# A change to a kernel

A Trainium2 kernel in raw Bass. Each change is traced through the code before it is run; then its result is given, and at the end why.

## The inputs

From the reference program:

~~~python
kernel_name = 'mk_conv_attn_hybrid_d2_conv_nchw128_1196d4'
~~~

The reference program's inputs, by name, type and shape:

~~~text
x: float32 [4, 128, 64, 64]
L0_conv_w_reduce: float32 [32, 128]
L0_conv_b_reduce: float32 [32]
L0_conv_w_span: float32 [392, 32]
L0_conv_b_span: float32 [392]
L1_attn_w_qkv: float32 [384, 128]
L1_attn_w_proj: float32 [128, 128]
L1_attn_b_proj: float32 [128]
L1_ffn_sigma: float32 [16]
L1_ffn_phi: float32 [4096, 16]
L1_ffn_M_u: float32 [4, 3, 128, 128]
L1_ffn_M_phi_plus: float32 [4, 16, 128, 128]
L1_ffn_M_phi_minus: float32 [4, 16, 128, 128]
L1_ffn_log_weights: float32 [4]
L1_ffn_gumbel: float32 [4]
~~~

## The kernel

This version passes the check below. Parts that the changes do not touch are left out, as marked.

~~~python
from contextlib import ExitStack
import concourse.bass as bass
from concourse import mybir
F32 = mybir.dt.float32
F16 = mybir.dt.float16
ALU = mybir.AluOpType
ACT = mybir.ActivationFunctionType
AX = mybir.AxisListType
P = 128
B = 4
IMG = 64
T = IMG * IMG
CH = 512
NCH = T // CH
ROWS = CH // IMG
KS = 7
DIL = 2
PAD = 6
GC = 8
CG = P // GC
CR = 32
TAPS = KS * KS
PW = IMG + 2 * PAD
POOL_TAPS = 4
PE_TAPS = KS - POOL_TAPS
PROD_ROWS = 4
# ... lines 27 to 32 left out
HEADS = 4
HD = P // HEADS
WIN = 64
NW = CH // WIN
NPAIR = NW // 2
NEG = -10000.0
NK = 16
NE = 4
AR = 3
HALF = T // 2
NBLK = HALF // P
NGRP = HALF // CH
PH_SCALE = 4096.0
U_SCALE = 256.0
HC = CH // 2
LINE = P + HALF
# ... lines 49 to 53 left out
def program(nc, x, w_reduce, b_reduce, w_span, b_span, w_qkv, w_proj, b_proj,
# ... lines 55 to 59 left out
    with top:
        def sb(name, shape, dt=F32, on=top):
            return on.enter_context(nc.sbuf_tensor(name, shape, dt))
        def ps(name, shape, on):
            return on.enter_context(nc.psum_tensor(name, shape, F32))
        def sem(name):
            return top.enter_context(nc.semaphore(name))
        X = sb("X", [P, B, T])
        weights = sb("weights", [P, 8, P])
        ident = weights[:, 0]
# ... lines 70 to 73 left out
        wqkvT = weights[:, 3:6]
        wprojT = weights[:, 6]
        bproj = sb("bproj", [P, 1])
# ... lines 77 to 267 left out
        with st1:
# ... lines 269 to 325 left out
            with nc.Block() as block:
# ... lines 327 to 360 left out
                def _(pe):
                    pe.sem_inc(summed, SUMMED)
                    pe.wait_ge(cw_in, 160)
                    for t in range(4):
                        last = nc.tensor.transpose(taps_ps[0:3 * CR, 0, t * 98:(t + 1) * 98],
# ... lines 366 to 420 left out
                def _(act):
# ... lines 422 to 425 left out
                    act.wait_ge(x_in, 16 * B)
                    act.wait_ge(wr_scaled, 1)
                    for b in range(B):
                        if b:
                            act.wait_ge(mul, KS + b * NCH * TAPS)
                        nc.scalar.activation(xpad[:, PAD:PAD + IMG, PAD:PAD + IMG],
                                             X[:, b].rearrange("p (h w) -> p h w", w=IMG), ACT.Identity,
                                             bias=dstat[:, 4, b:b + 1], scale=dstat[:, 2, b:b + 1]).then_inc(xpad_ready, 1)
# ... lines 434 to 438 left out
                def _(dve):
                    dve.sem_inc(mul, KS)
                    dve.sem_inc(x_added, 1)
# ... lines 442 to 454 left out
                    nc.vector.tensor_scalar(bred_n[:], bred[:, 0:1], rnorm[:, 3:4], RED_SCALE, ALU.mult,
                                            ALU.mult).then_inc(wr_scaled, 1)
# ... lines 457 to 464 left out
                    nc.vector.tensor_reduce(span_m[0:1, 1:2], taps_ps[0:1, 3, 0:KROWS], AX.X, ALU.max).then_inc(span_max, 1)
# ... lines 466 to 469 left out
                    link(nc.vector.tensor_scalar(span_m[:, 2:3], span_m[:, 2:3], 1.0 / (RED_SCALE * SPAN_SCALE), None,
                                                 ALU.mult))
                    link(nc.vector.tensor_copy(ws_hi[:], ws32[:]))
                    dve.wait_ge(low_rows, 3)
                    link(nc.vector.scalar_tensor_tensor(out=ws16[:], in0=ws_hi[:], scalar=low_row[0:KROWS], in1=ws32[:],
                                                        op0=ALU.mult, op1=ALU.add))
                    for k in range(TAPS):
                        src = ws16[:].rearrange("p (g k) -> p g k", k=TAPS)[:, :, k:k + 1]
                        last = nc.vector.tensor_copy(tapw[:, k].rearrange("p (g c) -> p g c", c=CG),
                                                     src.to_broadcast([KROWS, GC, CG]))
                    last.then_inc(tap_ready, 1)
                    dve.wait_ge(x_in, 16 * B)
                    for b in range(B):
                        for c in range(NCH):
                            last = nc.vector.bn_stats(bn[:, b, c], X[:, b, c * CH:(c + 1) * CH])
                    link(last)
                    for b in range(B):
                        last = nc.vector.bn_aggr(cstat[:, b], bn[:, b])
                    link(last)
                    nc.vector.tensor_copy(dstat[:, 0], cstat[:, :, 0]).then_inc(gn_a, 1)
                    dve.wait_ge(gmean, 1)
                    link(nc.vector.tensor_copy(dstat[:, 1], taps_ps[:, 1, 0:B]))
                    link(nc.vector.tensor_tensor(dstat[:, 3], dstat[:, 0], dstat[:, 1], ALU.subtract))
                    link(nc.vector.tensor_tensor(dstat[:, 4], dstat[:, 3], dstat[:, 3], ALU.mult))
                    nc.vector.tensor_tensor(dstat[:, 2], dstat[:, 4], cstat[:, :, 1], ALU.add).then_inc(gn_b, 1)
                    dve.wait_ge(gvar, 1)
                    nc.vector.tensor_copy(dstat[:, 5], taps_ps[:, 2, 0:B]).then_inc(gn_b, 1)
                    dve.wait_ge(gstd, 1)
                    link(nc.vector.reciprocal(dstat[:, 2], dstat[:, 3]))
                    nc.vector.scalar_tensor_tensor(out=dstat[:, 4], in0=dstat[:, 1], scalar=-1.0, in1=dstat[:, 2],
                                                   op0=ALU.mult, op1=ALU.mult).then_inc(gnorm, 1)
                    def add_involution(g, b, c):
                        dve.wait_ge(summed, (g + 2) * SUMMED)
                        xv = X[:, b, bass.ts(c, CH)]
                        nc.vector.scalar_tensor_tensor(out=xv, in0=psI[:], scalar=span_m[:, 2:3], in1=xv, op0=ALU.mult,
                                                       op1=ALU.add).then_inc(x_added, 1)
                    def chunk(b, c, before):
                        g = b * NCH + c
                        for i in range(KS):
# ... lines 509 to 511 left out
                            for j in range(KS):
                                t = i * KS + j
                                if t == ADD_AT and before:
                                    add_involution(*before)
# ... lines 516 to 518 left out
                                dst = prod[:, i % PROD_ROWS, j] if j < POOL_TAPS else direct[:, i, j - POOL_TAPS]
                                at = (c * ROWS + i * DIL) * PW + j * DIL
                                shifted = bass.AP(xpad, at, [[PW * PW, P], [PW, ROWS], [1, IMG]])
                                nc.vector.tensor_tensor(dst, taps_ps[:, j].rearrange("p (r w) -> p r w", w=IMG), shifted,
                                                        ALU.mult).then_inc(mul, 1)
                    for b in range(B):
                        for c in range(NCH):
                            dve.wait_ge(red_hi, b * NCH + c + 1)
                            low = red[2 * CR:3 * CR, c * CH:(c + 1) * CH]
                            nc.vector.scalar_tensor_tensor(out=low, in0=taps_ps[2 * CR:3 * CR, c % KS],
                                                           scalar=bred_n[2 * CR:3 * CR], in1=low, op0=ALU.add,
                                                           op1=ALU.subtract).then_inc(red_ready, 1)
                        dve.wait_ge(xpad_ready, b + 1)
                        chunk(b, 0, (b * NCH - 1, b - 1, NCH - 1) if b else None)
                        with dve.Fori(1, NCH, 1) as c:
                            chunk(b, c, (b * NCH + c - 1, b, c - 1))
                    add_involution(B * NCH - 1, B - 1, NCH - 1)
        SHARED = B * T
        shared = sb("shared", [P, SHARED])
        stN = ExitStack()
        XN = sb("XN", [P, B, 2 + T], on=stN)
        mean_col = sb("mean_col", [P, NCH, NCH], on=stN)
        spread = sb("spread", [NCH, NCH, P], on=stN)
        def layer_norm(name):
            st = ExitStack()
            with st:
# ... lines 545 to 548 left out
                psV = ps(f"{name}_psV", [NCH, CH], st)
                psS = ps(f"{name}_psS", [P, 3, CH], st)
                mean_ready, centred, squared, summed = (sem(f"{name}_{s}") for s in ("mean", "centred", "squared", "summed"))
                rooted, inverted, spread_out, normed, pads = (sem(f"{name}_{s}") for s in ("rooted", "inverted", "spread", "normed", "pads"))
                with nc.Block() as block:
                    @block.gpsimd
                    def _(pool):
                        nc.gpsimd.memset(XN[:, :, 0:2], 0.0).then_inc(pads, 1)
# ... lines 557 to 565 left out
                    def _(pe):
                        pe.sem_inc(summed, 1)
                        pe.wait_ge(pads, 5)
                        pe.sem_inc(spread_out, 1)
                        with pe.Fori(0, B, 1) as b:
                            def mean(c):
# ... lines 572 to 575 left out
                                nc.tensor.matmul(psM[:, c % 3], averager[:], X[:, b, c * CH:(c + 1) * CH],
                                                 start=True, stop=True).then_inc(mean_ready, 1)
                            def var(c):
# ... lines 579 to 581 left out
                                nc.tensor.matmul(psV[:], mean_col[:, c], sq[:, c % 2], start=(c == 0),
# ... lines 583 to 590 left out
                            for c in range(NCH):
# ... lines 592 to 595 left out
                                nc.tensor.matmul(psS[:, c % 3], spread[:, c], rstd, start=True,
                                                 stop=True).then_inc(spread_out, 1)
                    @block.scalar
                    def _(act):
                        act.sem_inc(rooted, 1)
                        with act.Fori(0, B, 1) as b:
                            for c in range(NCH):
                                act.wait_ge(centred, 1 + b * NCH + c + 1)
                                act.wait_ge(summed, 1 + b * NCH + max(c - 1, 0))
                                nc.scalar.activation(sq[:, c % 2], XN[:, b, 2 + c * CH:2 + (c + 1) * CH],
# ... lines 606 to 608 left out
                            nc.scalar.activation(var_sb, psV[:], ACT.Sqrt, bias=eps_col[0:NCH]).then_inc(rooted, 1)
                    @block.vector
                    def _(dve):
                        dve.sem_inc(centred, 1)
                        dve.sem_inc(inverted, 1)
                        dve.sem_inc(normed, 1)
                        with dve.Fori(0, B, 1) as b:
                            for c in range(NCH):
                                dve.wait_ge(mean_ready, b * NCH + c + 1)
                                nc.vector.scalar_tensor_tensor(
                                    out=XN[:, b, 2 + c * CH:2 + (c + 1) * CH], in0=psM[:, c % 3], scalar=-1.0,
                                    in1=X[:, b, c * CH:(c + 1) * CH], op0=ALU.mult, op1=ALU.add).then_inc(centred, 1)
                            dve.wait_ge(rooted, 1 + b + 1)
                            dve.wait_ge(spread_out, 1 + b * NCH)
                            nc.vector.reciprocal(rstd, var_sb).then_inc(inverted, 1)
                            for c in range(NCH):
# ... lines 625 to 627 left out
                                v = XN[:, b, 2 + c * CH:2 + (c + 1) * CH]
                                nc.vector.tensor_tensor(v, psS[:, c % 3], v, ALU.mult).then_inc(normed, 1)
        layer_norm("ln1")
        st2 = ExitStack()
        with st2:
            used = [0]
            def carve(*dims):
                size = 1
                for d in dims:
                    size *= d
                a = used[0]
                used[0] += size
                assert used[0] <= SHARED
                names = "abcdef"[:len(dims)]
                spec = f"p ({' '.join(names)}) -> p {' '.join(names)}"
                return shared[:, a:a + size].rearrange(spec, **dict(zip(names, dims)))
            xs = carve(2, NW, 2, WIN)
            qs = carve(2, CH)
            ks = carve(2, CH)
            vs = carve(2, NW, P)
            pr = carve(2, NPAIR, HEADS, WIN)
            pT = carve(2, 2, NPAIR, P)
            at = carve(2, CH)
            keep_mask = carve(1, WIN)
            neg_mask = carve(1, WIN)
            red1 = sb("red1", [P, 2, 3, HEADS * NPAIR], on=st2)
            psS = ps("psS", [P, HEADS, CH], st2)
            psV = ps("psV", [P, 2, CH], st2)
            psO = ps("psO", [P, 2, CH], st2)
            chunk_in = sem("chunk_in")
            qk_mm = sem("qk_mm")
            q_out = sem("q_out")
            k_out = sem("k_out")
            v_mm = sem("v_mm")
            v_out = sem("v_out")
            v_zero = sem("v_zero")
            mask_fill = sem("mask_fill")
            s_mm = sem("s_mm")
            s_out = sem("s_out")
            masked = sem("masked")
            maxed = sem("maxed")
            shifted_ = sem("shifted_")
            exped = sem("exped")
            sumd = sem("sumd")
            recd = sem("recd")
            probs = sem("probs")
            pt_mm = sem("pt_mm")
            pt_out = sem("pt_out")
            o_mm = sem("o_mm")
# ... lines 677 to 686 stand in the diff
                    nc.gpsimd.memset(neg_mask[:], 0.0).then_inc(mask_fill, 1)
                    pool.wait_ge(mask_fill, 2)
                    for w in range(2):
                        half = slice(w * WIN, (w + 1) * WIN)
                        for m, v in ((keep_mask, 0.0), (neg_mask, NEG)):
                            nc.gpsimd.affine_select(out=m[half], in_=m[half], compare_op=ALU.is_ge, fill=v, base=0,
# ... lines 693 to 843 stand in the diff
        for A in range(NGRP):
            cuts = sorted({0, CH} | {HALF // 2 ** e - A * CH for e in range(NE) if 0 < HALF // 2 ** e - A * CH < CH})
            SEGS.append([(c0, c1, sum(HALF // 2 ** e > A * CH + c0 for e in range(NE))) for c0, c1 in zip(cuts, cuts[1:])])
        st3 = ExitStack()
        with st3:
            mu = sb("mu", [P, NE, AR, P], on=st3)
            psA = ps("psA3", [P, 3, CH], st3)
            psU = ps("psU3", [P, 3, 4, P], st3)
            mu_in = sem("mu_in")
            mu_ready = sem("mu_ready")
            ar_mm = sem("ar_mm")
            ar_out = sem("ar_out")
            ut_mm = sem("ut_mm")
            u_hi = sem("u_hi")
            u_lo = sem("u_lo")
            AG = 2 * NGRP
            UG = 2 * NBLK // 4
            with nc.Block() as block:
                @block.sync
                def _(sp):
                    sp.dma_start(mu[:], m_u.rearrange("i a d e -> d i a e")).then_inc(mu_in, 16)
                    sp.wait_ge(mu_in, 16)
                @block.tensor
                def _(pe):
                    pe.wait_ge(mu_ready, NE)
                    for b in range(B):
                        for t in range(AG):
                            par, A = t // NGRP, t % NGRP
                            pe.wait_ge(ar_out, b * AG + (t - 2 if t >= 3 else 0))
                            for si, (c0, c1, ne) in enumerate(SEGS[A]):
                                for a in range(AR):
                                    lo = 2 + 2 * (A * CH + c0) + par - a
                                    last = nc.tensor.matmul(psA[:, t % 3, c0:c1], mu[:, ne - 1, a],
                                                            XN[:, b, lo:lo + 2 * (c1 - c0) - 1:2],
                                                            start=(a == 0), stop=(a == AR - 1))
                            last.then_inc(ar_mm, 1)
                            for r in (2 * t, 2 * t + 1) if UG == 2 * AG else (t,):
                                pe.wait_ge(u_lo, b * UG + (r - 2 if r >= 3 else 0))
                                for j in range(4):
                                    rp, rb = (4 * r + j) // NBLK, (4 * r + j) % NBLK
                                    first = 2 + rp + 2 * P * rb
                                    last = nc.tensor.transpose(psU[:, r % 3, j], XN[:, b, first:first + 2 * P - 1:2], ident[:])
                                last.then_inc(ut_mm, 1)
                @block.scalar
                def _(act):
                    for b in range(B):
                        for r in range(UG):
                            rp, rb = 4 * r // NBLK, 4 * r % NBLK
                            act.wait_ge(ut_mm, b * UG + r + 1)
                            nc.scalar.activation(U[:, b, rp, rb:rb + 4, 0], psU[:, r % 3], ACT.Copy,
                                                 scale=U_SCALE).then_inc(u_hi, 1)
                @block.vector
                def _(dve):
                    dve.wait_ge(mu_in, 16)
                    nc.vector.tensor_scalar(mu[:, 0], mu[:, 0], gate[:, 0:1], None, ALU.mult).then_inc(mu_ready, 1)
                    for e in range(1, NE):
                        dve.wait_ge(mu_ready, e)
                        nc.vector.scalar_tensor_tensor(out=mu[:, e], in0=mu[:, e], scalar=gate[:, e:e + 1],
                                                       in1=mu[:, e - 1], op0=ALU.mult, op1=ALU.add).then_inc(mu_ready, 1)
                    for b in range(B):
                        for t in range(AG):
# ... lines 905 to 907 left out
                            xv = X[:, b, lo:lo + 2 * CH - 1:2]
                            nc.vector.tensor_tensor(xv, psA[:, t % 3], xv, ALU.add).then_inc(ar_out, 1)
                            for r in (2 * t, 2 * t + 1) if UG == 2 * AG else (t,):
                                rp, rb = 4 * r // NBLK, 4 * r % NBLK
                                dve.wait_ge(u_hi, b * UG + r + 1)
                                nc.vector.scalar_tensor_tensor(out=U[:, b, rp, rb:rb + 4, 1], in0=psU[:, r % 3],
                                                               scalar=U_SCALE, in1=U[:, b, rp, rb:rb + 4, 0],
                                                               op0=ALU.mult, op1=ALU.subtract).then_inc(u_lo, 1)
        stN.close()
        st4 = ExitStack()
        with st4:
# ... lines 919 to 921 left out
            HB = HC // P
# ... lines 923 to 952 left out
            PASSES = B // 2
# ... lines 954 to 963 left out
            V_TMP = (NGRP - 1) * HC
            def w_no(n):
                return n // KINDS * (KINDS - 1) + max(n % KINDS - 1, 0)
            def differences(eng, ops, b, slot, tmp, step, ready, done):
                n = done
                for par in range(2):
# ... lines 970 to 973 left out
                    half = tmp[:, 0:V_TMP].rearrange("p (g i c) -> p g i c", g=NGRP - 1, i=HB)
                    whole = tmp[:, 0:CH].rearrange("p (n c) -> p n c", c=P)
                    both = tmp[:, CH:CH + HC].rearrange("p (n c) -> p n c", c=P)
                    v_half = v[:, :, 0:VD_AT].rearrange("p h (g i) c -> p h g i c", i=HB)
                    for out, in0, in1, op in (
                            (half, pairs[:, 0, 0], pairs[:, 1, 0], ALU.subtract),
                            (half, half, pairs[:, 0, 1], ALU.add),
                            (half, half, pairs[:, 1, 1], ALU.subtract),
                            (v_half[:, 0], half, None, None),
                            (v_half[:, 1], half, v_half[:, 0], ALU.subtract),
                            (whole, chunks[:, 0, 0], chunks[:, 1, 0], ALU.subtract),
                            (whole, whole, chunks[:, 0, 1], ALU.add),
                            (whole, whole, chunks[:, 1, 1], ALU.subtract),
                            (v[:, 0, D_AT:], whole, None, None),
                            (v[:, 1, D_AT:], whole, v[:, 0, D_AT:], ALU.subtract),
                            (both, whole[:, 0:HB], whole[:, HB:], ALU.subtract),
                            (v[:, 0, VD_AT:D_AT], both, None, None),
                            (v[:, 1, VD_AT:D_AT], both, v[:, 0, VD_AT:D_AT], ALU.subtract)):
                        if in1 is None:
                            last = ops.tensor_copy(out, in0)
                        else:
                            last = ops.tensor_tensor(out, in0, in1, op)
                        n += 1
                        last.then_inc(step, 1)
                        eng.wait_ge(step, n)
                eng.sem_inc(ready, 1)
            STEPS = 2 * 13
            with nc.Block() as block:
                @block.gpsimd
                def _(pool):
                    def load_lines(q, k):
                        at = (2 * k + q) * (8 * LINE)
                        pool.dma_start(SF[:, q], bass.AP(lines.tensor, at + F_FROM, [[1, P], [LINE, 2], [1, F_W]])).then_inc(f_in[q], 16)
                        pool.dma_start(SG[:, q], bass.AP(lines.tensor, at + 2 * LINE + G_FROM, [[1, P], [LINE, 2], [1, G_W]])).then_inc(f_in[q], 16)
                        pool.dma_start(SH[:, q], bass.AP(lines.tensor, at + 4 * LINE, [[1, P], [LINE, 4], [1, H_W]])).then_inc(f_in[q], 16)
                    def load_matrices(k):
                        for sign, m in enumerate((m_plus, m_minus)):
                            pool.dma_start(m_raw[:, sign], bass.AP(m.tensor, k * (P * P), [[P, P], [NK * P * P, NE], [1, P]])).then_inc(m_in, 16)
# ... lines 1012 to 1021 left out
                    for p in range(PASSES):
# ... lines 1023 to 1027 left out
                        with pool.Fori(1, NK, 1) as k:
                            reload(p * NK + k, k)
                @block.sync
                def _(sp):
                    for p in range(PASSES):
                        sp.wait_ge(y_added, 2 + 2 * (p + 1) * NK * MIX)
                        for b in (2 * p, 2 * p + 1):
                            sp.dma_start(out_v[:, b], X[:, b]).then_inc(stored, 16)
                    sp.wait_ge(stored, 16 * B)
                @block.tensor
                def _(pe):
                    pe.sem_inc(m_mm, 2)
                    def phase(p, k, q):
                        f = 2 * (p * NK + k) + q
                        def triple(out, blocks, line, y, width, first, final):
# ... lines 1043 to 1045 left out
                            for ul, fl in ((0, 0), (1, 0), (0, 1)):
                                last = nc.tensor.matmul(out, blocks[:, ul],
# ... lines 1048 to 1053 left out
                        def conv(n):
                            slot, par, kind = UNIT[n]
                            A = CHUNK[kind]
                            bank = psC[:, BANK[kind]]
                            src = par ^ q
                            shift = 0 if (q == 1 and par == 0) else 1
# ... lines 1060 to 1066 left out
                            if shares:
                                pe.wait_ge(w_out, f * WS + w_no(n) + 1)
                                for x, (_, v_blocks, ln, d) in enumerate(shares):
                                    for i in range(HB):
                                        last = triple(psW[:, w_no(n) % 2, 0:HC], v_blocks[:, i], ln[0],
                                                      shift + d * CH - i * P, HC, x == 0 and i == 0,
                                                      x == len(shares) - 1 and i == HB - 1)
                                last.then_inc(w_mm, 1)
# ... lines 1075 to 1078 left out
                            if A is not None:
                                for i in range(4):
                                    last = triple(bank[:, i * P:], u[:, 4 * A + i], f_line, shift, CH - i * P, i == 0, i == 3)
                            for x, (blocks, _, ln, d) in enumerate(shares):
                                for i in range(HB):
                                    triple(bank[:, 0:HC], blocks[:, HB + i], ln[1],
                                           shift + d * CH - i * P, HC, A is None and i == 0, False)
                                    last = triple(bank[:, HC:], blocks[:, i], ln[1],
                                                  shift + d * CH + HC - i * P, HC, False, True)
                            last.then_inc(c_mm, 1)
                        def mixdown(m):
                            n = MIXED[m]
                            A = CHUNK[UNIT[n][2]]
# ... lines 1092 to 1096 left out
                            for si, (c0, c1, ne) in enumerate(SEGS[A]):
                                last = nc.tensor.matmul(psY[:, m % 2, c0:c1], mt[:, q, ne - 1],
                                                        conv_sb[:, m % 2, c0:c1], start=(si == 0),
                                                        stop=True, skip_group_check=True)
                            last.then_inc(m_mm, 1)
# ... lines 1102 to 1118 left out
                def _(act):
                    act.sem_inc(c_out_act, 1)
                    act.sem_inc(w_out, 2)
                    for p in range(PASSES):
                        with act.Fori(0, NK, 1) as k:
                            for q in range(2):
                                f = 2 * (p * NK + k) + q
                                for n in range(UNITS):
                                    if n % KINDS == 0:
# ... lines 1128 to 1130 left out
                                        nc.scalar.activation(conv_sb[:, m % 2], psC[:, BANK[0]], ACT.Copy).then_inc(c_out_act, 1)
# ... lines 1132 to 1137 left out
                def _(dve):
# ... lines 1139 to 1141 left out
                    def phase(p, k, q):
# ... lines 1143 to 1157 left out
                        def combine(n):
# ... lines 1159 to 1164 left out
                            if CHUNK[kind] is None:
                                dst = d_sb
                            else:
                                m = MIXED.index(n)
                                dst = conv_sb[:, m % 2]
# ... lines 1170 to 1176 left out
                        def add(m):
# ... lines 1178 to 1180 left out
                            xv = X[:, 2 * p + slot, lo:lo + 2 * CH - 1:2]
# ... lines 1182 to 1216 left out
~~~

## The check

Each version is built for the chip and then run in the instruction-level simulator with its race detector on. The run must end, and the outputs must be finite and agree with the reference within bounds. A version can fail by a data race, a semaphore race, a deadlock, NaN or inf, wrong values, a read of memory that it has not written, or a refusal by the build. The simulator fills memory that was never written with NaN and refuses most reads of bytes that still belong to an earlier tile.

## Change 1, to the kernel above

~~~diff
--- before.py
+++ after.py
@@ -677,10 +677,8 @@
             o_out = sem("o_out")
             y_mm = sem("y_mm")
             y_out = sem("y_out")
-            NG2 = B * NCH // 2
+            ALL = B * NCH
             with nc.Block() as block:
-                def where(i, s):
-                    return (i * 2 + s) // NCH, (i * 2 + s) % NCH
                 @block.gpsimd
                 def _(pool):
                     nc.gpsimd.memset(keep_mask[:], 1.0).then_inc(mask_fill, 1)
@@ -693,151 +691,177 @@
                                                     pattern=[[0, 1], [-1, WIN]], channel_multiplier=1).then_inc(mask_fill, 1)
                     pool.wait_ge(mask_fill, 6)
                     nc.gpsimd.memset(vs[:], 0.0).then_inc(v_zero, 1)
+                    def windows(c, s, b, at):
+                        pool.wait_ge(v_mm, c + 1)
+                        src = XN[:, b, bass.ds(2 + at * CH, CH)].rearrange("p (n a t) -> p n a t", a=1, t=WIN)
+                        nc.gpsimd.tensor_copy(xs[:, s], src.to_broadcast([P, NW, 2, WIN])).then_inc(chunk_in, 1)
+                    def mask_off(c, s):
+                        pool.wait_ge(s_out, 2 + c + 1)
+                        sc = pr[:, s].rearrange("p n h k -> p (n h) k")
+                        nc.gpsimd.tensor_tensor(sc, sc, neg_mask.to_broadcast([P, NPAIR * HEADS, WIN]),
+                                                ALU.add).then_inc(masked, 1)
+                    def step(b, i, after_another):
+                        c = (b * NCH // 2 + i) * 2
+                        windows(c, 0, b, i * 2)
+                        if after_another:
+                            mask_off(c - 1, 1)
+                        windows(c + 1, 1, b, i * 2 + 1)
+                        mask_off(c, 0)
                     for b in range(B):
-                        with pool.Fori(0, NCH // 2, 1) as i:
-                            g = (b * NCH // 2 + i) * 2
-                            for s in range(2):
-                                pool.wait_ge(v_mm, 1 + g)
-                                src = XN[:, b, bass.ds(2 + (i * 2 + s) * CH, CH)].rearrange("p (n a t) -> p n a t", a=1, t=WIN)
-                                nc.gpsimd.tensor_copy(xs[:, s], src.to_broadcast([P, NW, 2, WIN])).then_inc(chunk_in, 1)
-                            for s in range(2):
-                                pool.wait_ge(s_out, 1 + g + s + 1)
-                                sc = pr[:, s].rearrange("p n h k -> p (n h) k")
-                                nc.gpsimd.tensor_tensor(sc, sc, neg_mask.to_broadcast([P, NPAIR * HEADS, WIN]),
-                                                        ALU.add).then_inc(masked, 1)
+                        step(b, 0, b > 0)
+                        with pool.Fori(1, NCH // 2, 1) as i:
+                            step(b, i, True)
+                    mask_off(ALL - 1, 1)
                 @block.tensor
                 def _(pe):
-                    pe.sem_inc(v_mm, 1)
-                    with pe.Fori(0, NG2, 1) as i:
-                        g = i * 2
-                        def scores(s):
-                            pe.wait_ge(chunk_in, g + s + 1)
-                            pe.wait_ge(y_out, 1 + g)
-                            if s:
-                                pe.wait_ge(q_out, g + 1)
-                                pe.wait_ge(k_out, g + 1)
-                            nc.tensor.matmul(psO[:, 0], wqkvT[:, 0], xs[:, s, :, 0], start=True, stop=True)
-                            nc.tensor.matmul(psO[:, 1], wqkvT[:, 1], xs[:, s, :, 0], start=True, stop=True).then_inc(qk_mm, 1)
-                            pe.wait_ge(pt_out, 1 + g)
-                            if s:
-                                pe.wait_ge(v_out, g + 1)
-                            for w in range(NW):
-                                both = xs[:, s, w].rearrange("p a t -> p (a t)")
-                                last = nc.tensor.matmul(psV[:, w // 4, (w % 4) * P:(w % 4 + 1) * P], both,
-                                                        wqkvT[:, 2], start=True, stop=True)
-                            last.then_inc(v_mm, 1)
-                            pe.wait_ge(q_out, g + s + 1)
-                            pe.wait_ge(k_out, g + s + 1)
-                            pe.wait_ge(s_out, 1 + g)
+                    pe.sem_inc(v_mm, 2)
+                    def scores(c, s):
+                        pe.wait_ge(chunk_in, c + 1)
+                        pe.wait_ge(y_out, c + 1)
+                        nc.tensor.matmul(psO[:, 0], wqkvT[:, 0], xs[:, s, :, 0], start=True, stop=True)
+                        nc.tensor.matmul(psO[:, 1], wqkvT[:, 1], xs[:, s, :, 0], start=True, stop=True).then_inc(qk_mm, 1)
+                        pe.wait_ge(pt_out, c + 1)
+                        for w in range(NW):
+                            both = xs[:, s, w].rearrange("p a t -> p (a t)")
+                            last = nc.tensor.matmul(psV[:, w // 4, (w % 4) * P:(w % 4 + 1) * P], both,
+                                                    wqkvT[:, 2], start=True, stop=True)
+                        last.then_inc(v_mm, 1)
+                        pe.wait_ge(q_out, c + 1)
+                        pe.wait_ge(k_out, c + 1)
+                        pe.wait_ge(s_out, c + 1)
+                        for n in range(NPAIR):
+                            for w in range(2):
+                                for h in range(HEADS):
+                                    tok = slice((2 * n + w) * WIN, (2 * n + w + 1) * WIN)
+                                    hp = slice(h * HD, (h + 1) * HD)
+                                    col = (s * NPAIR + n) * WIN
+                                    last = nc.tensor.matmul(psS[w * WIN:(w + 1) * WIN, h, col:col + WIN],
+                                                            qs[hp, s, tok], ks[hp, s, tok], start=True, stop=True)
+                        last.then_inc(s_mm, 1)
+                    def heads(c, s, scored):
+                        pe.wait_ge(probs, c + 1)
+                        pe.wait_ge(v_out, scored)
+                        for a in range(2):
                             for n in range(NPAIR):
-                                for w in range(2):
-                                    for h in range(HEADS):
-                                        tok = slice((2 * n + w) * WIN, (2 * n + w + 1) * WIN)
-                                        hp = slice(h * HD, (h + 1) * HD)
-                                        col = (s * NPAIR + n) * WIN
-                                        last = nc.tensor.matmul(psS[w * WIN:(w + 1) * WIN, h, col:col + WIN],
-                                                                qs[hp, s, tok], ks[hp, s, tok], start=True, stop=True)
-                            last.then_inc(s_mm, 1)
-                        def heads(s):
-                            pe.wait_ge(probs, g + s + 1)
-                            pe.wait_ge(v_out, g + 2)
-                            pe.wait_ge(pt_out, 1 + g + s)
-                            for a in range(2):
-                                for n in range(NPAIR):
-                                    last = nc.tensor.transpose(psV[:, a, n * P:(n + 1) * P],
-                                                               pr[:, s, n, 2 * a:2 * a + 2].rearrange("p h k -> p (h k)"), ident[:])
-                            last.then_inc(pt_mm, 1)
-                            pe.wait_ge(pt_out, 1 + g + s + 1)
-                            for n in range(NPAIR):
-                                for w in range(2):
-                                    for a in range(2):
-                                        hp = slice(a * 2 * HD, (a + 1) * 2 * HD)
-                                        tok = slice((2 * n + w) * WIN, (2 * n + w + 1) * WIN)
-                                        last = nc.tensor.matmul(psO[hp, 1, tok], vs[:, s, 2 * n + w, hp],
-                                                                pT[:, s, a, n, w * WIN:(w + 1) * WIN],
-                                                                start=True, stop=True)
-                            last.then_inc(o_mm, 1)
-                        def project(s):
-                            pe.wait_ge(o_out, g + s + 1)
-                            pe.wait_ge(y_out, 1 + g + s)
-                            nc.tensor.matmul(psO[:, 0], wprojT[:], at[:, s], start=True, stop=True).then_inc(y_mm, 1)
-                        scores(0)
-                        scores(1)
-                        heads(0)
-                        project(0)
-                        heads(1)
-                        project(1)
+                                last = nc.tensor.transpose(psV[:, a, n * P:(n + 1) * P],
+                                                           pr[:, s, n, 2 * a:2 * a + 2].rearrange("p h k -> p (h k)"), ident[:])
+                        last.then_inc(pt_mm, 1)
+                        pe.wait_ge(pt_out, 2 + c + 1)
+                        pe.wait_ge(k_out, scored)
+                        pe.wait_ge(q_out, scored)
+                        for n in range(NPAIR):
+                            for w in range(2):
+                                for a in range(2):
+                                    hp = slice(a * 2 * HD, (a + 1) * 2 * HD)
+                                    tok = slice((2 * n + w) * WIN, (2 * n + w + 1) * WIN)
+                                    last = nc.tensor.matmul(psO[hp, 1, tok], vs[:, s, 2 * n + w, hp],
+                                                            pT[:, s, a, n, w * WIN:(w + 1) * WIN],
+                                                            start=True, stop=True)
+                        last.then_inc(o_mm, 1)
+                        pe.wait_ge(o_out, c + 1)
+                        nc.tensor.matmul(psO[:, 0], wprojT[:], at[:, s], start=True, stop=True).then_inc(y_mm, 1)
+                    def step(c, after_another):
+                        scores(c, 0)
+                        if after_another:
+                            heads(c - 1, 1, c + 1)
+                        else:
+                            pe.wait_ge(v_out, 1)
+                        scores(c + 1, 1)
+                        heads(c, 0, c + 2)
+                    step(0, False)
+                    with pe.Fori(1, ALL // 2, 1) as i:
+                        step(2 * i, True)
+                    heads(ALL - 1, 1, ALL)
                 @block.scalar
                 def _(act):
-                    act.sem_inc(pt_out, 1)
+                    act.sem_inc(pt_out, 2)
                     act.wait_ge(v_zero, 1)
-                    with act.Fori(0, NG2, 1) as i:
-                        g = i * 2
-                        for s in range(2):
-                            act.wait_ge(qk_mm, g + s + 1)
-                            nc.scalar.activation(qs[:, s], psO[:, 0], ACT.Copy, scale=HD ** -0.5).then_inc(q_out, 1)
-                            act.wait_ge(v_mm, 1 + g + s + 1)
-                            for j in range(2):
-                                half = slice(j * WIN, (j + 1) * WIN)
-                                dst = vs[half, s].rearrange("p w (a j c) -> p (w a) j c", a=2, j=2)[:, :, j]
-                                src = psV[half].rearrange("p b (w a j c) -> p (b w a) j c", a=2, j=2, c=HD)[:, :, j]
-                                last = nc.scalar.activation(dst, src, ACT.Copy)
-                            last.then_inc(v_out, 1)
-                        for s in range(2):
-                            act.wait_ge(shifted_, g + s + 1)
-                            nc.scalar.activation(pr[:, s], pr[:, s], ACT.Exp).then_inc(exped, 1)
-                        for s in range(2):
-                            act.wait_ge(pt_mm, g + s + 1)
-                            nc.scalar.activation(pT[:, s].rearrange("p a n q -> p a (n q)"), psV[:], ACT.Copy).then_inc(pt_out, 1)
-                            act.wait_ge(o_mm, g + s + 1)
-                            nc.scalar.activation(at[:, s], psO[:, 1], ACT.Copy).then_inc(o_out, 1)
+                    def query_value(c, s):
+                        act.wait_ge(qk_mm, c + 1)
+                        nc.scalar.activation(qs[:, s], psO[:, 0], ACT.Copy, scale=HD ** -0.5).then_inc(q_out, 1)
+                        act.wait_ge(v_mm, 2 + c + 1)
+                        for j in range(2):
+                            half = slice(j * WIN, (j + 1) * WIN)
+                            dst = vs[half, s].rearrange("p w (a j c) -> p (w a) j c", a=2, j=2)[:, :, j]
+                            src = psV[half].rearrange("p b (w a j c) -> p (b w a) j c", a=2, j=2, c=HD)[:, :, j]
+                            last = nc.scalar.activation(dst, src, ACT.Copy)
+                        last.then_inc(v_out, 1)
+                    def probabilities_out(c, s):
+                        act.wait_ge(shifted_, c + 1)
+                        nc.scalar.activation(pr[:, s], pr[:, s], ACT.Exp).then_inc(exped, 1)
+                        act.wait_ge(pt_mm, c + 1)
+                        nc.scalar.activation(pT[:, s].rearrange("p a n q -> p a (n q)"), psV[:], ACT.Copy).then_inc(pt_out, 1)
+                        act.wait_ge(o_mm, c + 1)
+                        nc.scalar.activation(at[:, s], psO[:, 1], ACT.Copy).then_inc(o_out, 1)
+                    def step(c, after_another):
+                        query_value(c, 0)
+                        if after_another:
+                            probabilities_out(c - 1, 1)
+                        query_value(c + 1, 1)
+                        probabilities_out(c, 0)
+                    step(0, False)
+                    with act.Fori(1, ALL // 2, 1) as i:
+                        step(2 * i, True)
+                    probabilities_out(ALL - 1, 1)
                 @block.vector
                 def _(dve):
-                    dve.sem_inc(y_out, 1)
-                    dve.sem_inc(s_out, 1)
+                    dve.sem_inc(y_out, 2)
+                    dve.sem_inc(s_out, 2)
                     dve.wait_ge(mask_fill, 6)
+                    rows = [pr[:, s].rearrange("p n h k -> p (n h) k") for s in range(2)]
+                    def spread_row(v):
+                        return v.rearrange("p (m a) -> p m a", a=1).to_broadcast([P, HEADS * NPAIR, WIN])
+                    def keys_out(c, s):
+                        dve.wait_ge(qk_mm, c + 1)
+                        nc.vector.tensor_copy(ks[:, s], psO[:, 1]).then_inc(k_out, 1)
+                    def mask(c, s):
+                        dve.wait_ge(s_mm, c + 1)
+                        src = psS[:, :, s * NPAIR * WIN:(s + 1) * NPAIR * WIN].rearrange("p h (n k) -> p h n k", k=WIN)
+                        keep = keep_mask.rearrange("p (a b) k -> p a b k", a=1).to_broadcast([P, HEADS, NPAIR, WIN])
+                        nc.vector.tensor_tensor(pr[:, s].rearrange("p n h k -> p h n k"), src, keep,
+                                                ALU.mult).then_inc(s_out, 1)
+                    def find_maxima(c, s):
+                        dve.wait_ge(masked, c + 1)
+                        nc.vector.tensor_reduce(red1[:, s, 0], rows[s], AX.X, ALU.max).then_inc(maxed, 1)
+                    def shift(c, s):
+                        dve.wait_ge(maxed, c + 1)
+                        nc.vector.tensor_tensor(rows[s], rows[s], spread_row(red1[:, s, 0]),
+                                                ALU.subtract).then_inc(shifted_, 1)
+                    def normalise(c, s):
+                        dve.wait_ge(exped, c + 1)
+                        nc.vector.tensor_reduce(red1[:, s, 1], rows[s], AX.X, ALU.add).then_inc(sumd, 1)
+                        dve.wait_ge(sumd, c + 1)
+                        nc.vector.reciprocal(red1[:, s, 2], red1[:, s, 1]).then_inc(recd, 1)
+                        dve.wait_ge(recd, c + 1)
+                        nc.vector.tensor_tensor(rows[s], rows[s], spread_row(red1[:, s, 2]),
+                                                ALU.mult).then_inc(probs, 1)
+                    def add_projection(c, b, at_chunk):
+                        dve.wait_ge(y_mm, c + 1)
+                        xv = X[:, b, bass.ts(at_chunk, CH)]
+                        nc.vector.scalar_tensor_tensor(out=xv, in0=psO[:, 0], scalar=bproj[:], in1=xv,
+                                                       op0=ALU.add, op1=ALU.add).then_inc(y_out, 1)
+                    def step(b, i, before):
+                        c = (b * NCH // 2 + i) * 2
+                        keys_out(c, 0)
+                        if before:
+                            normalise(c - 1, 1)
+                        mask(c, 0)
+                        find_maxima(c, 0)
+                        if before:
+                            add_projection(c - 1, *before)
+                        shift(c, 0)
+                        keys_out(c + 1, 1)
+                        normalise(c, 0)
+                        mask(c + 1, 1)
+                        find_maxima(c + 1, 1)
+                        add_projection(c, b, i * 2)
+                        shift(c + 1, 1)
                     for b in range(B):
-                        with dve.Fori(0, NCH // 2, 1) as i:
-                            g = (b * NCH // 2 + i) * 2
-                            rows = [pr[:, s].rearrange("p n h k -> p (n h) k") for s in range(2)]
-                            def spread_row(v):
-                                return v.rearrange("p (m a) -> p m a", a=1).to_broadcast([P, HEADS * NPAIR, WIN])
-                            def keys_out(s):
-                                dve.wait_ge(qk_mm, g + s + 1)
-                                nc.vector.tensor_copy(ks[:, s], psO[:, 1]).then_inc(k_out, 1)
-                            def mask(s):
-                                dve.wait_ge(s_mm, g + s + 1)
-                                src = psS[:, :, s * NPAIR * WIN:(s + 1) * NPAIR * WIN].rearrange("p h (n k) -> p h n k", k=WIN)
-                                keep = keep_mask.rearrange("p (a b) k -> p a b k", a=1).to_broadcast([P, HEADS, NPAIR, WIN])
-                                nc.vector.tensor_tensor(pr[:, s].rearrange("p n h k -> p h n k"), src, keep,
-                                                        ALU.mult).then_inc(s_out, 1)
-                            def shift(s):
-                                dve.wait_ge(masked, g + s + 1)
-                                nc.vector.tensor_reduce(red1[:, s, 0], rows[s], AX.X, ALU.max).then_inc(maxed, 1)
-                                dve.wait_ge(maxed, g + s + 1)
-                                nc.vector.tensor_tensor(rows[s], rows[s], spread_row(red1[:, s, 0]),
-                                                        ALU.subtract).then_inc(shifted_, 1)
-                            def normalise(s):
-                                dve.wait_ge(exped, g + s + 1)
-                                nc.vector.tensor_reduce(red1[:, s, 1], rows[s], AX.X, ALU.add).then_inc(sumd, 1)
-                                dve.wait_ge(sumd, g + s + 1)
-                                nc.vector.reciprocal(red1[:, s, 2], red1[:, s, 1]).then_inc(recd, 1)
-                                dve.wait_ge(recd, g + s + 1)
-                                nc.vector.tensor_tensor(rows[s], rows[s], spread_row(red1[:, s, 2]),
-                                                        ALU.mult).then_inc(probs, 1)
-                            keys_out(0)
-                            mask(0)
-                            keys_out(1)
-                            shift(0)
-                            mask(1)
-                            normalise(0)
-                            shift(1)
-                            normalise(1)
-                            for s in range(2):
-                                dve.wait_ge(y_mm, g + s + 1)
-                                xv = X[:, b, bass.ts(i * 2 + s, CH)]
-                                nc.vector.scalar_tensor_tensor(out=xv, in0=psO[:, 0], scalar=bproj[:], in1=xv,
-                                                               op0=ALU.add, op1=ALU.add).then_inc(y_out, 1)
+                        step(b, 0, (b - 1, NCH - 1) if b else None)
+                        with dve.Fori(1, NCH // 2, 1) as i:
+                            step(b, i, (b, i * 2 - 1))
+                    normalise(ALL - 1, 1)
+                    add_projection(ALL - 1, B - 1, NCH - 1)
         layer_norm("ln2")
         U = shared[:].bitcast(F16).rearrange("p (b q n h c) -> p b q n h c", b=B, q=2, n=NBLK, h=2)
         SEGS = []
~~~

### Trace

1. The diff, hunk by hunk.
- Setup: `NG2` and `where` go; `ALL = B * NCH` = 32 arrives.
- gpsimd: `windows` writes `xs[:, s]` and increments `chunk_in`; `mask_off` adds `neg_mask` into `pr[:, s]` and increments `masked`. They are now staggered by one chunk, with `Fori(1, 4)` and a tail.
- tensor: `scores(c, s)` and `heads(c, s, scored)` touch `psO`, `psV`, `psS`. `v_mm` is seeded with 2.
- scalar: `query_value` and `probabilities_out` touch `qs`, `vs`, `pr`, `pT`, `at`. `pt_out` is seeded with 2.
- vector: `keys_out`, `mask`, `find_maxima`, `shift`, `normalise`, `add_projection` touch `ks`, `pr`, `red1`, `X`. `y_out` and `s_out` are seeded with 2.

2. Orders per engine (S = scores, H = heads, W = windows, M = mask_off).
- PE: S0, S1, H0, S2, H1, S3, H2, ..., S31, H30, H31.
- Pool: W0, W1, M0, W2, M1, W3, M2, ..., W31, M30, M31. A batch edge (b=1, i=0, c=8) gives W8, M7, W9, M8, because `after_another` is true.
- ACT: qv0, qv1, po0, qv2, po1, ..., qv31, po30, po31.
- DVE: K0, mask0, max0, shift0, K1, norm0, mask1, max1, add0, shift1, then K2, norm1, mask2, max2, add1, shift2, K3, norm2, mask3, max3, add2, shift3.
Every chunk appears exactly once. For b=1, i=0 the vector `before` is (0, 7), chunk 7 of batch 0, which matches c-1 = 7.

3. Can this interleaving deadlock? First trip:
- W0 and W1 need `v_mm` 1 and 2, and the seed 2 meets both. S0 needs `chunk_in` 1, `y_out` 1 and `pt_out` 1, then `q_out` 1 and `k_out` 1 from qv0 and K0, and `s_out` 1 from the seed. PE then waits for `v_out` 1, given by qv0 once `v_mm` is 3.
- S1 needs `chunk_in` 2, and seeds meet its `y_out` and `pt_out` 2. Its `k_out` 2 needs K1, which follows max0 and shift0. max0 needs `masked` 1 from M0, which needs `s_out` 3 from mask0, which needs S0's `s_mm`. None of these depends on S1's score matmuls.
- K1 needs `qk_mm` 2, which S1 issues before waiting for `k_out`.
- H0 needs `probs` 1: norm0 waits for `exped` 1 from po0, which follows qv1. qv1 needs `v_mm` 4 from S1, given before S1 waits for `q_out`. H0's `pt_out` 3 and `o_out` 1 come from the same po0. add0 gets `y_mm` 1.
- Before add0, DVE has mask1 (S1's `s_mm`) and max1 (`masked` 2). M1 follows W2, which needs `v_mm` 3, given by S0. Nothing closes a circle.

4. Middle trip, c = 2.
- S2 needs `chunk_in` 3 (W2 done), `y_out` 3 (add0), `pt_out` 3 (po0), `q_out` 3 (qv2, after po0), `k_out` 3 (K2, after shift1) and `s_out` 3.
- H1 needs `probs` 2: norm1 follows K2 and waits for po1's Exp, which follows qv2 and needs `shifted_` 2.
- H1's projection frees add1. On DVE it stands behind mask2 and max2; M2 follows W3, which needs `v_mm` 4 from S1. S3 then needs `y_out` 4, from add1. All of these are reachable, and the odd half-step has the same form.
- At the tail, H31 waits for `probs` 32, `v_out` 32, `k_out` 32, `q_out` 32 and `pt_out` 34. po31 and norm31 close them; M31 gives max31 its `masked` 32, and add31 gets `y_mm` 32. No cycle appears.

5. Is bank `psO[:, 0]` ever shared by two live values? S(c) writes Q there. The previous content is projection c-2, and `pe.wait_ge(y_out, c + 1)` with seed 2 demands c-1 additions, so 0..c-2 are read. The projection of H(c-1) overwrites Q(c) only after `pe.wait_ge(q_out, scored)` with scored = c+1. For S1 the previous content is Q0, and S0 ended with `q_out` 1. Bank 0 is therefore handed over cleanly.

6. `psO[:, 1]`: K(c) replaces the head output of c-2, and H(c-2) waited for `o_out` c-1. The head matmuls of H(c-1) replace K(c) after `k_out` c+1. In the tail, scored = `ALL` = 32 counts all keys. `psO[:, 1]` holds one value at a time.

7. `psV`: is the V of one chunk overwritten before ACT reads it? S(c) writes V after `pt_out` c+1, meaning c-1 real copies, so pT of 0..c-2 is out. V(c-1) must be out too: H(c-2) waited for `v_out` c. S1 has no head in front of it, and the line `pe.wait_ge(v_out, 1)` fills that gap. H(c-1) transposes after `v_out` c+1. Those lines close it.

8. `psS` is subtler: all four banks carry both halves, so a PE write of columns for s and a DVE read of columns for 1-s can collide in a bank. The Trainium skill's PSUM page says a collision goes by bank and quadrant, not address. `pe.wait_ge(s_out, c + 1)` covers only mask 0..c-2; can mask(c-1) run during S(c)'s score matmuls? These also wait for `k_out` c+1, given by K(c). DVE issues mask1 before K2 and mask0 before K1, and its queue is strict FIFO. The page also says that the next VectorE operation does not start until the pipe empties unless not held. Here max(c-1) stands between: it waits for `masked` c, which needs M(c-1), which waited for `s_out` c+2, raised at completion of mask(c-1). K(c) follows that wait. mask(c-1) is therefore complete through real semaphores.

9. SBUF slots, two per buffer.
- `xs[:, s]`: W(c) waits for `v_mm` c+1, so the V matmuls of S(c-2) are complete; the Q and K matmuls precede them and matmuls complete in program order.
- `qs`, `ks`: written after `qk_mm` c+1, behind S(c-2)'s score matmuls on PE.
- `vs[:, s]`: qv(c) follows po(c-2), which waited for `o_mm` c-1, so the readers have finished. `pT` is covered alike, as po(c) comes later still.
- `at[:, s]`: po(c) writes after `o_mm` c+1, given by head matmuls issued after projection c-2.

10. `pr[:, s]`: mask(c) waits for `s_mm` c+1, and S(c) stands after H(c-2), the last reader. The chain then runs s_out, masked, maxed, shifted_, exped, sumd, recd, probs, each waited for at c+1. Is `mask_off`'s threshold right? It waits for `s_out` 2+c+1, which matches the new seed; ACT likewise uses `v_mm` 2+c+1 and PE uses `pt_out` 2+c+1. No seeded wait kept the old offset of 1.

11. `red1`: slot 0 is written by max(c) and read by shift(c). Between them comes add(c-1), which touches `psO`, `X` and `bproj` only. shift(c) waits for `maxed` c+1. max(c+2) rewrites the slot after waiting for `masked` c+3, downstream of shift(c) through Exp and H(c).

12. Semaphore races: every semaphore is raised by one engine only, in order, seeds included, so no wait can be met by rival increments. The seeds are `sem_inc` with 2; the printed code already seeds `mul` with `KS`.

13. Indices and operands: `at = i * 2 + 1` reaches 7, so the last window is 2 + 7·512 .. 4098 = 2+T. `bass.ts(i * 2 - 1, CH)` at i=1 is chunk 1, with c-1 = b·8+1, correct. The parameter `at` in `windows` hides the buffer `at`, which Pool does not use. Pool still touches only SBUF. A literal `bass.ds(2, CH)` at i=0 is new; int arguments in `bass.ts` already occur. No printed line uses `NG2` or `where` after removal.

14. Weighing: no fault was met. The riskiest access is S(c)'s score write into `psS` beside mask(c-1) in the same banks; `pe.wait_ge(k_out, c + 1)`, behind `dve.wait_ge(masked, c + 1)` of the previous chunk, closes it. The forecast is a pass, with small doubt left for the unseen lines and the detector's strictness.

Verdict before the run: it passes the check (chance of passing: 88 in 100).

### Result

The version passed the check.

## Why change 1 passed

A near version failed with a data race:

~~~text
PsumBankConflict: PSUM bank conflict (core 0): PE WRITE(psV) and the earlier Activation READ(psV) both use PSUM bank 4, partitions 0-31, and nothing orders them: the earlier instruction is Activation instruction #98 and engine PE is only synchronized with Activation instructions through #97.
Prior Instruction I-6716 : ACT Activation wait:S[v_mm]>=3 out=[dt.float32@shared_set+4096:[[16384, 64], [64, 16], [1, 32]]] in=[dt.float32@psV_set:[[1024, 64], [64, 16], [1, 32]], 0, 1, 0] func=ActivationFunctionType.Copy 
[cut]
~~~

From that version to this one:

~~~diff
--- before.py
+++ after.py
@@ -765,4 +765,6 @@
                         if after_another:
                             heads(c - 1, 1, c + 1)
+                        else:
+                            pe.wait_ge(v_out, 1)
                         scores(c + 1, 1)
                         heads(c, 0, c + 2)
~~~

The weak place is the hand-over of `psV` between `scores(0, 0)` and `scores(1, 1)`. The second call guards its V matmuls with `pe.wait_ge(pt_out, c + 1)`, that is 2, which the seed `act.sem_inc(pt_out, 2)` meets. In later trips `pe.wait_ge(v_out, scored)` inside `heads` stands before each `scores`; in `step(0, False)` no head comes between. The added `pe.wait_ge(v_out, 1)` fills that gap. The kernel before the change had `if s:` with `pe.wait_ge(v_out, g + 1)` there.

The near version lacks only this `else`. Its message names PE WRITE(psV) against Activation READ(psV) in bank 4. The reader waits for `S[v_mm]>=3`, which is `2 + c + 1` at chunk 0 in `query_value`. PE knows Activation only through #97, likely the `qs` copy behind `q_out`; the reader is #98. The PE instruction is cut from the message, so that it is the V matmul of `scores(1, 1)` is likely.

The rule comes from the message: the two uses of one bank must be ordered. The Trainium skill's PSUM page has the same rule, guarding by bank and quadrant. The remaining buffers are held by the waits traced, but for one hand-over that step 5 leaves out: in the tail, projection 31 overwrites projection 30 in `psO[:, 0]`, and there H31's wait for `probs` 32 stands behind add30 in DVE order. The simulator's pass agrees, and a run on the chip is not run.

The trace in hindsight. Step 7 decided it: it found that S1 has no head in front of it and named `pe.wait_ge(v_out, 1)`, the very line the near version lacks. Two steps have false words. Step 10 says of the chain from `s_out` to `probs` "each waited for at c+1"; `mask_off` waits for `s_out` at 2+c+1, as the same step says further on. Step 8 credits the PSUM page with the rule that the next VectorE operation waits for the pipe to empty; that rule stands on the skill's VectorE page, and the step's conclusion does not rest on it. Step 13 closes the literal `bass.ds(2, CH)` by analogy with `bass.ts`, a guess; the build's acceptance settles it. Step 14 ranks `psS` as riskiest, while the run shows the fault next door was in `psV`. The pass also settles, for the simulator, the doubts over deadlock and over the detector's strictness.

To carry over. When a loop is software-pipelined and its first trip skips a block, list the waits inside that block and check that the first trip still meets each one another way, above all where a seeded semaphore makes the remaining wait pass at once.
